# A change to a kernel

A Trainium2 kernel in Tile. Each change is traced through the code before it is run; then its result is given, and at the end why.

## The kernel

This version passes the check below. Parts that the changes do not touch are left out, as marked.

~~~python
import math
from contextlib import ExitStack
import concourse.bass as bass
import concourse.tile as tile
from concourse import mybir
from concourse.bass import ds
from concourse.masks import make_identity
from concourse._compat import with_exitstack
F32 = mybir.dt.float32
BF16 = mybir.dt.bfloat16
I32 = mybir.dt.int32
AF = mybir.ActivationFunctionType
ALU = mybir.AluOpType
AX = mybir.AxisListType
P = 128
CH = 16
ROUND = 16
RING = 64
BINS = 64
NBLK = 512
GT = 4
FAR = float(1 << 21)
NEG = -1e30
HUGE = 3e38
# ... lines 25 to 32 stand in the diff
    for s in range(int(4 * lam) + 64):
        below += p
        tail.append(n * (1.0 - below))
        p *= lam / (s + 1)
    out = []
    for t in range(tiles):
        allowed = max(0.02, t * P - 2.0 * math.sqrt(t * P))
        out.append(max(4, next(s for s, x in enumerate(tail) if x <= allowed)))
    return out
@with_exitstack
def gnn_kernel(ctx: ExitStack, tc: tile.TileContext, x, src, dst, etype, ntype, Wk, Wq, Wv, Wa,
               Watt, Wmsg, pri, skip, ln_g, ln_b, ff_w, ff_b, out):
    nc = tc.nc
    N, D = x.shape
    E = src.shape[0]
    L, NT = Wk.shape[:2]
    H, RT, HS = Watt.shape[1:4]
    NTILE = -(-N // P)
    NP = NTILE * P
    KB = NBLK // P
    BL = -(-E // NBLK)
    EC = KB * BL
    EP = P * EC
    ELAST = E - (P - 1) * EC
# ... lines 57 to 63 stand in the diff
    assert max(profile) + 1 <= RING
    NODST = BINS * P - 1
    dram = ctx.enter_context(tc.tile_pool(name="dram", bufs=1, space=bass.MemoryType.DRAM))
    const = ctx.enter_context(tc.tile_pool(name="const", bufs=1))
    def dtile(name, shape, dt=F32):
        return dram.tile(shape, dt, tag=name, name=name)
    tables = [dtile(f"table{i}", [ROWS, ROW]) for i in range(L)]
    qrows = dtile("qrows", [NP, P])
    hid = dtile("hid", [NP, P])
    xperm = dtile("xperm", [NP, P])
    tyrow = dtile("tyrow", [NP])
    states = [dtile(f"state{i}", [NP, 2 * H + P]) for i in range(L)]
    recs = dtile("recs", [NP, 4], I32)
    over = dtile("over", [NP, 2], I32)
# ... lines 78 to 81 left out
    ident = ctile("ident", [P, P])
    make_identity(nc, ident)
    eps = ctile("eps", [P, 1])
    nc.vector.memset(eps, EPS)
    init = ctile("init", [P, 2 * H + P])
    nc.vector.memset(init, 0.0)
    nc.vector.memset(init[:, 0:H], MINIT)
    for state in states:
        nc.sync.dma_start(
            out=state.rearrange("(t p) c -> p t c", p=P),
            in_=init[:, None, :].to_broadcast([P, NTILE, 2 * H + P]),
        )
    def rows_bc(name, ap):
        t = ctile(name, [P, ap.shape[-1]])
        nc.sync.dma_start(out=t, in_=ap[None, :].to_broadcast([P, ap.shape[-1]]))
        return t
    idx_all = ctile("idx_all", [P, SLOTS], I32)
    pen_all = ctile("pen_all", [P, SLOTS], BF16)
    rec = ctile("rec", [P, NTILE, 4], I32)
    alpha = [ctile(f"al{i}", [P, NTILE]) for i in range(L)]
    beta = [ctile(f"be{i}", [P, NTILE]) for i in range(L)]
    n_over = ctile("n_over", [1, 1], I32)
    keep = ExitStack()
    kp = keep.enter_context(tc.tile_pool(name="keep", bufs=1, side="right"))
    bounds = kp.tile([P, KB], F32, tag="bounds", name="bounds")
    prep = ExitStack()
    pp = prep.enter_context(tc.tile_pool(name="prep", bufs=1, side="right"))
# ... lines 109 to 118 left out
    before = pp.tile([P, 1], I32, tag="before")
    nc.vector.memset(before, -1)
    nc.sync.dma_start(out=before[1:P], in_=bass.AP(tensor=dst.tensor, offset=dst.offset + EC - 1,
                                                  ap=[[EC, P - 1], [1, 1]]))
    comb = pp.tile([P, EC], I32, tag="comb")
    nc.vector.scalar_tensor_tensor(comb, src_i, float(RT), typ_i, op0=ALU.mult, op1=ALU.add)
    dst_f = pp.tile([P, EC + 1], F32, tag="dst_f")
    nc.vector.tensor_copy(dst_f[:, 1:], dst_i)
    nc.vector.tensor_copy(dst_f[:, 0:1], before)
# ... lines 128 to 135 left out
    with tc.tile_pool(name="prep_ps", bufs=1, space=bass.MemoryType.PSUM) as pps:
# ... lines 137 to 139 left out
        nc.vector.tensor_reduce(bad, tmp, axis=AX.X, op=ALU.add)
# ... lines 141 to 146 left out
    with tc.If(unsorted > 0):
        sort_edges(tc, ident, dst_i, comb, dsort, csort, EC, NTILE, N, EP)
# ... lines 149 to 152 left out
    wp = ctx.enter_context(tc.tile_pool(name="wp", bufs=1))
    ap = ctx.enter_context(tc.tile_pool(name="ap", bufs=2))
    def bank(i):
        return ps.tile([P, GT * P], F32, tag=f"b{i}", name=f"b{i}")
    def load_typed(name, w, bufs=1):
        t = wp.tile([P, NT, P], F32, tag=name, name=name, bufs=bufs)
        nc.sync.dma_start(out=t, in_=w.rearrange("t d o -> d t o"))
        return t
    pp = keep.enter_context(tc.tile_pool(name="prep2", bufs=1, side="right"))
# ... lines 162 to 171 left out
    for t0 in range(0, NC1, CB):
# ... lines 173 to 182 left out
    blk = pp.tile([P, NC1], F32, tag="blk")
# ... lines 184 to 188 left out
    for t0 in range(0, NC1, CB):
        n = min(CB, NC1 - t0)
        part = sp.tile([P, CB, BL], I32, tag="part", name="part")
        for t in range(n):
            nc.gpsimd.indirect_dma_start(
                out=part[:, t], out_offset=None, in_=dsort,
                in_offset=bass.IndirectOffsetOnAxis(ap=blk_i[:, t0 + t : t0 + t + 1], axis=0),
                bounds_check=NBLK - 1, oob_is_err=False)
# ... lines 197 to 199 left out
    nc.vector.scalar_tensor_tensor(begin, blk, float(BL), begin, op0=ALU.mult, op1=ALU.add)
# ... lines 201 to 235 left out
    for c0 in range(0, BT, 448):
        for lhs, to in ((ones_b, total), (upper, ahead)):
# ... lines 238 to 253 left out
        tc.declare_no_dep(s.ins, group="recs", reason="every node has a position of its own")
# ... lines 255 to 257 left out
    pp = stage.enter_context(tc.tile_pool(name="slots", bufs=1, side="right"))
# ... lines 259 to 261 left out
    slot = pp.tile([P, RING], F32, tag="slot")
    nc.gpsimd.iota(slot, pattern=[[1, RING]], base=0, channel_multiplier=0, allow_small_or_imprecise_dtypes=True)
    empty = pp.tile([P, SLOTS], F32, tag="empty")
    for t in range(NTILE):
        span = slice(offset[t], offset[t] + profile[t])
        nc.gpsimd.indirect_dma_start(
            out=idx_all[:, span], out_offset=None, in_=csort,
            in_offset=bass.IndirectOffsetOnAxis(ap=rec[:, t, 0:1], axis=1),
            bounds_check=EP - 1, oob_is_err=False)
        nc.vector.tensor_scalar(empty[:, span], slot[:, : profile[t]], deg_p[:, t : t + 1], None, op0=ALU.is_ge)
    nc.vector.tensor_scalar(pen_all, empty, -HUGE, HUGE, op0=ALU.mult, op1=ALU.add)
    nc.vector.scalar_tensor_tensor(pen_all, empty, NEG, pen_all, op0=ALU.mult, op1=ALU.add)
# ... lines 274 to 290 left out
    for g in GROUPS:
        n = len(g)
        diag = pp.tile([P, GT, P], BF16, tag="diag", name="diag", bufs=2)
        nc.vector.tensor_tensor(diag[:, :n], ident[:, None, :].to_broadcast([P, n, P]),
                                ty[:, g[0] : g[0] + n, None].to_broadcast([P, n, P]), op=ALU.mult)
        row_ps = bank(2)
        nc.tensor.matmul(row_ps[0:1, : n * P], ones_b[:, 0:1], diag[:, :n].rearrange("p j m -> p (j m)"),
                         start=True, stop=True)
        row = pp.tile([1, GT * P], F32, tag="row", name="row", bufs=2)
        nc.scalar.copy(row[:, : n * P], row_ps[0:1, : n * P])
        nc.sync.dma_start(out=tyrow[g[0] * P : (g[0] + n) * P][None, :], in_=row[:, : n * P])
    kinds = pp.tile([P, NT], F32, tag="kinds")
    nc.gpsimd.iota(kinds, pattern=[[1, NT]], base=0, channel_multiplier=0, allow_small_or_imprecise_dtypes=True)
    one_of = pp.tile([P, NTILE, NT], F32, tag="one_of")
    nc.vector.tensor_tensor(one_of, ty[:, :, None].to_broadcast([P, NTILE, NT]),
                            kinds[:, None, :].to_broadcast([P, NTILE, NT]), op=ALU.is_equal)
    for i in range(L):
        sk = pp.tile([P, NT], F32, tag="sk", name=f"sk{i}")
        nc.sync.dma_start(out=sk, in_=skip[i][None, :].to_broadcast([P, NT]))
        pick = pp.tile([P, NTILE, NT], F32, tag="pick", name=f"pick{i}")
        nc.vector.tensor_tensor(pick, one_of, sk[:, None, :].to_broadcast([P, NTILE, NT]), op=ALU.mult)
        nc.vector.tensor_reduce(alpha[i], pick, axis=AX.X, op=ALU.add)
# ... lines 313 to 315 left out
        nc.vector.tensor_scalar(beta[i], alpha[i], -1.0, 1.0, op0=ALU.mult, op1=ALU.add)
        nc.vector.tensor_scalar(alpha[i], alpha[i], 0.5, None, op0=ALU.mult)
    for g in GROUPS:
        n = len(g)
        xg = pp.tile([P, GT, P], F32, tag="xg", name="xg", bufs=2)
        if g[-1] == NTILE - 1:
            nc.vector.memset(xg, 0.0)
        for j, t in enumerate(g):
            nc.gpsimd.indirect_dma_start(
                out=xg[:, j], out_offset=None, in_=x,
                in_offset=bass.IndirectOffsetOnAxis(ap=rec[:, t, 2:3], axis=0),
                bounds_check=N - 1, oob_is_err=False)
        nc.sync.dma_start(out=xperm[g[0] * P : (g[0] + n) * P].rearrange("(j p) d -> p j d", p=P), in_=xg[:, :n])
    g_bc = [rows_bc(f"g{i}", ln_g[i]) for i in range(L)]
    b_bc = [rows_bc(f"b{i}", ln_b[i]) for i in range(L)]
# ... lines 331 to 333 left out
    def load_nodes(pool, n0, n):
        t = pool.tile([P, GT, P], F32, tag="rows", name="rows")
        full = min(n, (N - n0) // P)
        if full < n:
            nc.vector.memset(t, 0.0)
        if full:
            nc.sync.dma_start(out=t[:, :full], in_=x[n0 : n0 + full * P].rearrange("(j p) d -> p j d", p=P))
        if full < n:
            left = N - n0 - full * P
            nc.sync.dma_start(out=t[:left, full], in_=x[n0 + full * P : N])
        return t
    def load_group(pool, tag, ap, t0, n):
        t = pool.tile([P, GT, P], F32, tag=tag, name=tag)
        nc.sync.dma_start(out=t[:, :n], in_=ap[t0 * P : (t0 + n) * P].rearrange("(j p) d -> p j d", p=P))
        return t
    def load_types(n0, n, by_position):
        tf = ap.tile([P, GT * P], F32, tag="types", name="types")
        if by_position:
            nc.sync.dma_start(out=tf[:, :n], in_=tyrow[ds(n0, n)][None, :].to_broadcast([P, n]))
            return tf
        ti = ap.tile([P, GT * P], I32, tag="types_i", name="types_i", bufs=1)
        valid = min(n, N - n0)
        if valid < n:
            nc.vector.memset(ti, -1)
        nc.sync.dma_start(out=ti[:, :valid], in_=ntype[n0 : n0 + valid][None, :].to_broadcast([P, valid]))
        nc.vector.tensor_copy(tf[:, :n], ti[:, :n])
        return tf
    def load_blocks(name, w):
        wide = 2 if ROWT else H
        t = wp.tile([P, RT, wide * HS], F32, tag=name, name=name)
        nc.vector.memset(t, 0.0)
        for h in range(H):
            c = h % wide * HS
            nc.sync.dma_start(out=t[h * HS : (h + 1) * HS, :, c : c + HS], in_=w[h].rearrange("t d o -> d t o"))
        return t
    def load_project(layer):
        w = {"k": load_typed("wk", Wk[layer]), "v": load_typed("wv", Wv[layer])}
        bk = load_blocks("bk", Watt[layer])
        bv = load_blocks("bv", Wmsg[layer])
        pr = wp.tile([P, RT], F32, tag="pr", name="pr")
        for h in range(H):
            nc.sync.dma_start(out=pr[h * HS : (h + 1) * HS], in_=pri[layer, h][None, :].to_broadcast([HS, RT]))
# ... lines 376 to 408 stand in the diff
        for t0 in range(0, RT, per):
            for half, (c, blk) in enumerate((("k", bk), ("v", bv))):
                for g in range(P // width):
                    rows = slice(g * width, (g + 1) * width)
                    evacuations[0] += 1
                    tab = bank(banks[evacuations[0] % len(banks)])
                    nc.tensor.matmul(tab, cT[c][rows, nodes], blk[rows, t0 : t0 + per].rearrange("p t o -> p (t o)"),
                                     start=True, stop=True)
                    c0 = half * P + g * width
                    to = st[:, t0 : t0 + per, c0 : c0 + width]
                    if both and evacuations[0] % 16 in (1, 3, 6, 8, 10, 13, 15):
                        nc.vector.tensor_copy(to, tab.rearrange("p (t o) -> p t o", o=width))
                    else:
# ... lines 422 to 428 stand in the diff
    w, bk, bv = load_project(0)
    for t0 in range(0, NTILE, GT):
# ... lines 431 to 442 stand in the diff
    keep.close()
    rp = ctx.enter_context(tc.tile_pool(name="ring", bufs=1, side="right"))
    ring = rp.tile([P, RING, ROW], F32, tag="ring", name="ring")
    nc.vector.memset(ring, 0.0)
    low = rp.tile([P, NTILE, 2], I32, tag="low", name="low")
    bp = ctx.enter_context(tc.tile_pool(name="bp", bufs=2))
    def gather(layer, idx, s, place):
        nc.gpsimd.indirect_dma_start(
            out=ring[:, place], out_offset=None, in_=tables[layer],
            in_offset=bass.IndirectOffsetOnAxis(ap=idx[:, s : s + 1], axis=0),
# ... lines 453 to 526 stand in the diff
        with tc.For_i(0, rounds, 1):
            nc.sync.dma_start(out=over.rearrange("(t p) c -> p t c", p=P), in_=low)
            with tc.For_i(0, NP, P) as n0:
                lo = bp.tile([P, 2], I32, tag="lo", name="lo")
                nc.sync.dma_start(out=lo, in_=over[ds(n0, P)])
                wi = bp.tile([P, ROUND], I32, tag="wi", name="wi")
                nc.vector.memset(wi, 0)
                nc.gpsimd.indirect_dma_start(
                    out=wi, out_offset=None, in_=csort,
                    in_offset=bass.IndirectOffsetOnAxis(ap=lo[:, 0:1], axis=1), bounds_check=EP - 1, oob_is_err=False)
                lo_f = bp.tile([P, 1], F32, tag="lo_f", name="lo_f")
                nc.vector.tensor_copy(lo_f, lo[:, 1:2])
                no = bp.tile([P, ROUND], F32, tag="no", name="no")
                nc.gpsimd.iota(no, pattern=[[1, ROUND]], base=0, channel_multiplier=0,
                               allow_small_or_imprecise_dtypes=True)
                nc.vector.tensor_scalar(no, no, lo_f, None, op0=ALU.is_ge)
                limit = bp.tile([P, ROUND], F32, tag="limit", name="limit")
                nc.vector.tensor_scalar(limit, no, -HUGE, HUGE, op0=ALU.mult, op1=ALU.add)
                nc.vector.scalar_tensor_tensor(no, no, NEG, limit, op0=ALU.mult, op1=ALU.add)
# ... lines 546 to 552 stand in the diff
                for i in range(ROUND):
# ... lines 554 to 661 stand in the diff
        while a < b:
            m = min(b - a, CH, RING - a % RING)
# ... lines 664 to 712 stand in the diff
            tc.tile_pool(name="cnt_ps", bufs=1, space=bass.MemoryType.PSUM) as cps:
        def tl(name, cols, dt=F32):
            return cp.tile([P, cols], dt, tag=name, name=name)
        lanes = tl("lanes", P)
        nc.gpsimd.iota(lanes, pattern=[[1, P]], base=0, channel_multiplier=0,
                       allow_small_or_imprecise_dtypes=True)
        part = tl("part", 1)
        nc.gpsimd.iota(part, pattern=[[1, 1]], base=0, channel_multiplier=1,
                       allow_small_or_imprecise_dtypes=True)
        lower = tl("lower", P)
        nc.vector.tensor_scalar(lower, lanes, part, None, op0=ALU.is_lt)
# ... lines 724 to 727 left out
        rank = tl("rank", EC)
        seen = tl("seen", NTILE)
        nc.vector.memset(seen, 0.0)
        def split(c):
# ... lines 732 to 744 left out
            nc.vector.tensor_scalar(oh_lo, lanes, lo, None, op0=ALU.is_equal)
            oh_hi = tl("oh_hi", NTILE)
            nc.vector.tensor_scalar(oh_hi, lanes[:, :NTILE], hi, None, op0=ALU.is_equal)
            return d_f, oh_lo, oh_hi
        def look_up(oh_lo, oh_hi, values, to):
            t_ps = cps.tile([P, P], F32, tag="t_ps", name="t_ps")
            nc.tensor.transpose(t_ps, oh_lo, ident)
            oh_t = tl("oh_t", P)
            nc.vector.tensor_copy(oh_t, t_ps)
# ... lines 754 to 756 left out
            nc.vector.tensor_tensor(picked, s_ps, oh_hi, op=ALU.mult)
            nc.vector.tensor_reduce(to, picked, axis=AX.X, op=ALU.add)
        with tc.For_i(0, EC, 1) as c:
            d_f, oh_lo, oh_hi = split(c)
            d_ps = cps.tile([P, P], F32, tag="d_ps", name="d_ps")
            nc.tensor.transpose(d_ps, d_f.to_broadcast([P, P]), ident)
            same = tl("same", P)
            nc.vector.scalar_tensor_tensor(same, d_ps, d_f, lower, op0=ALU.is_equal, op1=ALU.mult)
            r0 = tl("r0", 1)
            nc.vector.tensor_reduce(r0, same, axis=AX.X, op=ALU.add)
# ... lines 767 to 769 left out
            nc.vector.tensor_copy(rank[:, ds(c, 1)], r1)
# ... lines 771 to 773 left out
        sums = tl("sums", NTILE)
        sum_ps = cps.tile([P, NTILE], F32, tag="s_ps", name="sum_ps")
        nc.tensor.matmul(sum_ps, ones, seen, start=True, stop=True)
        nc.vector.tensor_copy(sums, sum_ps)
# ... lines 778 to 780 left out
        nc.vector.tensor_tensor_scan(starts, none, sums, 0.0, op0=ALU.add, op1=ALU.add)
        nc.vector.tensor_sub(starts, starts, sums)
# ... lines 783 to 785 left out
        with tc.For_i(0, EC, 1) as c:
            d_f, oh_lo, oh_hi = split(c)
            to = tl("to", 1)
            look_up(oh_lo, oh_hi, starts, to)
            r1 = tl("r1", 1)
            nc.vector.tensor_copy(r1, rank[:, ds(c, 1)])
            nc.vector.tensor_tensor(to, to, r1, op=ALU.add)
            nc.vector.tensor_scalar(r1, d_f, float(N), FAR, op0=ALU.is_ge, op1=ALU.mult)
            to_i = tl("to_i", 1, I32)
            nc.vector.tensor_tensor(to_i, to, r1, op=ALU.add)
            for rows, t in ((dsort, dst_i), (csort, comb)):
# ... lines 797 to 804 left out
def kernel(**inputs):
# ... lines 806 to 812 left out
    for name in _INS:
        a = _np.ascontiguousarray(inputs[name])
        arrays[f"in_{name}_dram"] = a
        args.append(nc.dram_tensor(f"in_{name}_dram", a.shape, _mybir.dt.from_np(a.dtype), kind="ExternalInput").ap())
    args.append(nc.dram_tensor("out_0_dram", inputs["x"].shape, F32, kind="ExternalOutput").ap())
# ... lines 818 to 821 left out
~~~

## The check

Each version is built for the chip and then run in the instruction-level simulator with its race detector on. The run must end, and the outputs must be finite and agree with the reference within bounds. A version can fail by a data race, a semaphore race, a deadlock, NaN or inf, wrong values, a read of memory that it has not written, or a refusal by the build. The simulator fills memory that was never written with NaN and refuses most reads of bytes that still belong to an earlier tile. Tile gives a tile its slot at its first write; tiles of one tag take their slots in the order in which the code first writes them, while other ready work may be reordered; a deadlock over slots is found when the kernel is built.

## Change 1, to the kernel above

~~~diff
--- before.py
+++ after.py
@@ -25,8 +25,73 @@
 MINIT = -1e25
 EPS = 1e-5
 ROWT = True
-STEPS = {("queries", 0): 9, ("queries", 1): 1, ("behind", False): 20, ("tile", False): 8,
-         ("behind", True): 12, ("tile", True): 0}
+XM = 4
+PLAN_US = None
+GATHER_US = 1.31
+HOP_US = 0.12
+class When:
+    def __init__(self):
+        self.us = None
+class Lock:
+    def __init__(self):
+        self.free, self.queue = 0.0, []
+    def take(self):
+        w = When()
+        if self.free is None:
+            self.queue.append(w)
+        else:
+            w.us, self.free = self.free, None
+        return w
+    def give(self, us):
+        if self.queue:
+            self.queue.pop(0).us = us
+        else:
+            self.free = us
+class Plan:
+    def __init__(self, us=0.0):
+        self.free = {e: us for e in ("PE", "DVE", "ACT", "POOL", "SP")}
+        self.threads, self.born = [], 0
+    def spawn(self, steps, rank, us=0.0):
+        self.born += 1
+        t = [rank, self.born, us, steps, None]
+        self.threads.append(t)
+        self.step(t, None)
+    def step(self, t, us):
+        try:
+            t[4] = t[3].send(us)
+        except StopIteration:
+            self.threads.remove(t)
+    def start(self, t):
+        engines, _, needs = t[4]
+        us = t[2]
+        for x in needs:
+            at = x.us if isinstance(x, When) else x
+            if at is None:
+                return None
+            us = max(us, at)
+        names = engines if isinstance(engines, tuple) else (engines,)
+        took = t[4][1] if isinstance(t[4][1], tuple) else (t[4][1],) * len(names)
+        return min((max(us, self.free[e]) + d, max(us, self.free[e]), e) for e, d in zip(names, took))
+    def run(self):
+        while self.threads:
+            best = None
+            for t in self.threads:
+                at = self.start(t)
+                if at is not None:
+                    key = (at[1], t[0], t[1])
+                    if best is None or key < best[0]:
+                        best = (key, t, at)
+            assert best is not None, "the plan is stuck"
+            _, t, (end, _, e) = best
+            self.free[e] = end
+            end += HOP_US
+            self.step(t, (end, e) if isinstance(t[4][0], tuple) else end)
+def dve_us(n):
+    return 0.08 + n / 960
+def act_us(n):
+    return 0.12 + n / 1250
+def pe_us(n):
+    return 0.06 + n / 600
 def slot_profile(n, e, tiles):
     lam = e / n
     p, below, tail = math.exp(-lam), 0.0, []
@@ -57,7 +122,8 @@
     assert D == P and H * HS == P and 0 < ELAST <= EC and NTILE < BINS and GT * P == 512
     ROWS = NP * RT
     ROW = 2 * P
-    GROUPS = [list(range(t, min(t + GT, NTILE))) for t in range(0, NTILE, GT)]
+    cut = [*range(0, NTILE - 5, GT), *range(NTILE - 5, NTILE, 2), NTILE]
+    GROUPS = [list(range(a, b)) for a, b in zip(cut, cut[1:])]
     profile = slot_profile(N, E, NTILE)
     offset = [sum(profile[:t]) for t in range(NTILE)]
     SLOTS = sum(profile)
@@ -376,33 +442,95 @@
         nc.vector.tensor_scalar(pr, pr, float(HS) ** -0.5, None, op0=ALU.mult)
         nc.vector.tensor_tensor(bk, bk, pr[:, :, None].to_broadcast(list(bk.shape)), op=ALU.mult)
         return w, bk, bv
-    def transposed(rows, n):
+    def transposed(rows, n, needs=()):
+        us = yield "PE", 4 * pe_us(P), needs
+        t_ps = bank(4)
+        for j in range(n):
+            nc.tensor.transpose(t_ps[:, j * P : (j + 1) * P], rows[:, j], ident)
+        return t_ps, us
+    def typed(xT, types, M, maps, to, needs):
+        acc, busy, masks = {}, {}, {}
+        def mask(t):
+            us = yield "DVE", dve_us(M), [*needs, busy.get(t - XM, 0.0)]
+            xm = ap.tile([P, GT * P], F32, tag="xm", name="xm", bufs=XM)
+            nc.vector.scalar_tensor_tensor(xm[:, :M], types[:, :M], float(t), xT[:, :M],
+                                           op0=ALU.is_equal, op1=ALU.mult)
+            masks[t] = xm, us
+        yield from mask(0)
+        yield from mask(1)
+        for t in range(NT):
+            xm, us = masks.pop(t)
+            for c, w in maps.items():
+                end = yield "PE", pe_us(M), [us, *needs]
+                if t == 0:
+                    acc[c] = bank(to[c])
+                nc.tensor.matmul(acc[c][:, :M], w[:, t], xm[:, :M], start=(t == 0), stop=(t == NT - 1))
+            busy[t] = end
+            if t + 2 < NT:
+                yield from mask(t + 2)
+        return acc, end
+    def run(steps):
+        try:
+            at = steps.send(None)
+            while True:
+                at = steps.send((0.0, at[0][0]) if isinstance(at[0], tuple) else 0.0)
+        except StopIteration as end:
+            return end.value
+    st = wp.tile([P, RT, ROW], F32, tag="st", name="st")
+    def table_rows(cT, j, bk, bv, banks, needs):
+        nodes = slice(j * P, (j + 1) * P)
+        width = 2 * HS if ROWT else P
+        per = GT * P // width
+        i, last = 0, 0.0
+        for t0 in range(0, RT, per):
+            for half, (c, blk) in enumerate((("k", bk), ("v", bv))):
+                for g in range(P // width):
+                    rows = slice(g * width, (g + 1) * width)
+                    us = yield "PE", 0.32, needs
+                    tab = bank(banks[i % len(banks)])
+                    i += 1
+                    nc.tensor.matmul(tab, cT[c][rows, nodes], blk[rows, t0 : t0 + per].rearrange("p t o -> p (t o)"),
+                                     start=True, stop=True)
+                    c0 = half * P + g * width
+                    to = st[:, t0 : t0 + per, c0 : c0 + width]
+                    us, e = yield ("ACT", "DVE"), (act_us(512), dve_us(512) + 0.3), [us, *needs]
+                    if e == "ACT":
+                        nc.scalar.copy(to, tab.rearrange("p (t o) -> p t o", o=width))
+                    else:
+                        nc.vector.tensor_copy(to, tab.rearrange("p (t o) -> p t o", o=width))
+                    last = max(last, us)
+        return last
+    def columns(acc, c, M, needs=()):
+        us = yield "ACT", act_us(M), needs
+        t = ap.tile([P, GT * P], F32, tag=c + "T", name=c + "T", bufs=1)
+        nc.scalar.copy(t[:, :M], acc[c][:, :M])
+        return t, us
+    def transposed0(rows, n):
         t_ps = bank(4)
         for j in range(n):
             nc.tensor.transpose(t_ps[:, j * P : (j + 1) * P], rows[:, j], ident)
         return t_ps
-    def typed(xT, types, M, maps):
+    def typed0(xT, types, M, maps):
         acc = {c: bank("kvq".index(c)) for c in maps}
         for t0 in range(0, NT, 2):
-            xm = ap.tile([P, 2, GT * P], F32, tag="xm", name="xm")
+            xm = [ap.tile([P, GT * P], F32, tag="xm", name="xm", bufs=XM) for i in range(2)]
             for i in range(2):
-                nc.vector.scalar_tensor_tensor(xm[:, i, :M], types[:, :M], float(t0 + i), xT[:, :M],
+                nc.vector.scalar_tensor_tensor(xm[i][:, :M], types[:, :M], float(t0 + i), xT[:, :M],
                                                op0=ALU.is_equal, op1=ALU.mult)
             for i in range(2):
                 for c, w in maps.items():
-                    nc.tensor.matmul(acc[c][:, :M], w[:, t0 + i], xm[:, i, :M],
+                    nc.tensor.matmul(acc[c][:, :M], w[:, t0 + i], xm[i][:, :M],
                                      start=(t0 + i == 0), stop=(t0 + i == NT - 1))
             yield
         return acc
-    def run(steps):
+    def run0(steps):
         while True:
             try:
                 next(steps)
             except StopIteration as end:
                 return end.value
     evacuations = [0]
-    st = wp.tile([P, RT, ROW], F32, tag="st", name="st")
-    def table_rows(cT, j, bk, bv, banks, both):
+    def table_rows0(cT, j, bk, bv, banks, both):
         nodes = slice(j * P, (j + 1) * P)
         width = 2 * HS if ROWT else P
         per = GT * P // width
@@ -422,7 +550,7 @@
                         nc.scalar.copy(to, tab.rearrange("p (t o) -> p t o", o=width))
                     if g % 2:
                         yield
-    def columns(acc, c, M):
+    def columns0(acc, c, M):
         t = ap.tile([P, GT * P], F32, tag=c + "T", name=c + "T", bufs=1)
         nc.scalar.copy(t[:, :M], acc[c][:, :M])
         return t
@@ -431,12 +559,12 @@
         n0, n = t0 * P, min(GT, NTILE - t0)
         rows = load_nodes(ap, n0, n)
         types = load_types(n0, n * P, False)
-        acc = run(typed(transposed(rows, n), types, n * P, w))
-        cT = {c: columns(acc, c, n * P) for c in "kv"}
+        acc = run0(typed0(transposed0(rows, n), types, n * P, w))
+        cT = {c: columns0(acc, c, n * P) for c in "kv"}
         for j in range(n):
             r0 = (n0 + j * P) * RT
             dest = tables[0][r0 : r0 + P * RT].rearrange("(p t) c -> p t c", t=RT)
-            run(table_rows(cT, j, bk, bv, (3, 7, 6, 5, 2), True))
+            run0(table_rows0(cT, j, bk, bv, (3, 7, 6, 5, 2), True))
             for s0 in range(0, RT, 8):
                 nc.sync.dma_start(out=dest[:, s0 : s0 + 8], in_=st[:, s0 : s0 + 8])
     stage.close()
@@ -453,74 +581,78 @@
             bounds_check=ROWS - 1, oob_is_err=False)
     def heads(t):
         return t.rearrange("p (h d) -> p h d", h=H)
-    def attend(layer, pieces, pen, n, q, before, acc, free):
+    def attend(layer, pieces, pen, n, q, before, acc, landed, free, needs):
+        got = yield "SP", 0.4, ()
         state = bp.tile([P, 2 * H + P], F32, tag="state", name="state")
         nc.sync.dma_start(out=state, in_=before)
-        sc = bank(6)[:, : (n + 1) * H].rearrange("p (s h) -> p s h", h=H)
-        s0 = 0
+        got += 2.5
+        s0, sc = 0, None
         for r in pieces:
             m = r.stop - r.start
             kk = ring[:, r, :P]
+            us = yield "DVE", dve_us(m * P), [*landed[s0 : s0 + m], *needs]
+            if sc is None:
+                sc = bank(6)[:, : (n + 1) * H].rearrange("p (s h) -> p s h", h=H)
             nc.vector.tensor_tensor(kk, kk, q[:, None, :].to_broadcast([P, m, P]), op=ALU.mult)
-            yield
+            us = yield "DVE", dve_us(m * P), ()
             nc.vector.tensor_reduce(sc[:, s0 : s0 + m], kk.rearrange("p s (h d) -> p s h d", h=H), axis=AX.X, op=ALU.add)
             s0 += m
-            yield
+        yield "DVE", 4 * dve_us(n * H) + 0.2, [got]
         nc.vector.tensor_tensor(sc[:, :n], sc[:, :n], pen[:, :n, None].to_broadcast([P, n, H]), op=ALU.min)
         nc.vector.tensor_copy(sc[:, n], state[:, :H])
         top = bp.tile([P, H], F32, tag="top", name="top")
         nc.vector.tensor_reduce(top, sc.rearrange("p s h -> p h s"), axis=AX.X, op=ALU.max)
+        us = yield "DVE", 0.0, ()
         nc.vector.tensor_tensor(sc, sc, top[:, None, :].to_broadcast([P, n + 1, H]), op=ALU.subtract)
+        exped = yield "ACT", act_us(n * H) + 1.0, [us]
         nc.scalar.activation(sc, sc, AF.Exp)
-        yield
+        s0 = held = 0
+        sums, left, fresh = None, [], True
         den = bp.tile([P, H], F32, tag="den", name="den")
+        for r in pieces:
+            m = r.stop - r.start
+            vv = ring[:, r, P:]
+            us = yield "DVE", dve_us(m * P), [exped]
+            nc.vector.tensor_tensor(
+                vv.rearrange("p s (h d) -> p s h d", h=H), vv.rearrange("p s (h d) -> p s h d", h=H),
+                sc[:, s0 : s0 + m, :, None].to_broadcast([P, m, H, HS]), op=ALU.mult)
+            left += [slice(c, min(c + GT, r.stop)) for c in range(r.start, r.stop, GT)]
+            if m >= GT or not fresh:
+                left.sort(key=lambda c: c.start - c.stop)
+                summed = yield "PE", sum(pe_us((c.stop - c.start) * P) for c in left), [us]
+                if sums is None:
+                    sums = bank(7)
+                for c in left:
+                    nc.tensor.matmul(sums[:, : (c.stop - c.start) * P], ident, ring[:, c, P:],
+                                     start=fresh, stop=(c is left[-1] and s0 + m == n))
+                    fresh = False
+                left = []
+            s0 += m
+            held += m
+            if not left:
+                free(held, summed)
+                held = 0
+        yield "DVE", dve_us(n * H) + 0.5, [exped]
         nc.vector.tensor_reduce(den, sc[:, :n].rearrange("p s h -> p h s"), axis=AX.X, op=ALU.add)
         nc.vector.tensor_tensor(state[:, H : 2 * H], state[:, H : 2 * H], sc[:, n], op=ALU.mult)
         nc.vector.tensor_tensor(den, den, state[:, H : 2 * H], op=ALU.add)
         nc.vector.tensor_tensor(heads(acc), heads(state[:, 2 * H :]),
                                 sc[:, n, :, None].to_broadcast([P, H, HS]), op=ALU.mult)
-        on_pe = layer == L - 1
+        us = yield "DVE", dve_us(GT * P) + 0.25, [summed]
         add = bp.tile([P, P], F32, tag="add", name="add")
-        sums, left, fresh = bank(7) if on_pe else None, [], True
-        s0 = held = 0
-        for r in pieces:
-            m = r.stop - r.start
-            vv = ring[:, r, P:]
-            nc.vector.tensor_tensor(
-                vv.rearrange("p s (h d) -> p s h d", h=H), vv.rearrange("p s (h d) -> p s h d", h=H),
-                sc[:, s0 : s0 + m, :, None].to_broadcast([P, m, H, HS]), op=ALU.mult)
-            yield
-            if on_pe:
-                left += [slice(c, min(c + GT, r.stop)) for c in range(r.start, r.stop, GT)]
-                if m >= GT or not fresh:
-                    left.sort(key=lambda c: c.start - c.stop)
-                    for c in left:
-                        nc.tensor.matmul(sums[:, : (c.stop - c.start) * P], ident, ring[:, c, P:],
-                                         start=fresh, stop=(c is left[-1] and s0 + m == n))
-                        fresh = False
-                    left = []
-            else:
-                nc.vector.tensor_reduce(add, vv.rearrange("p s c -> p c s"), axis=AX.X, op=ALU.add)
-                nc.vector.tensor_tensor(acc, acc, add, op=ALU.add)
-            s0 += m
-            held += m
-            if not left:
-                free(held)
-                held = 0
-            yield
-        if on_pe:
-            nc.vector.tensor_reduce(add, sums.rearrange("p (j c) -> p c j", j=GT), axis=AX.X, op=ALU.add)
-            nc.vector.tensor_tensor(acc, acc, add, op=ALU.add)
+        nc.vector.tensor_reduce(add, sums.rearrange("p (j c) -> p c j", j=GT), axis=AX.X, op=ALU.add)
+        nc.vector.tensor_tensor(acc, acc, add, op=ALU.add)
         return top, den
-    def query(xT, types, M, wq, n, to):
-        acc = yield from typed(xT, types, M, {"q": wq})
-        qT = columns(acc, "q", M)
-        return q_rows(qT, n, to)
-    def q_rows(qT, n, to):
+    def query(xT, types, M, wq, n, to, needs):
+        acc, us = yield from typed(xT, types, M, {"q": wq}, {"q": to}, needs)
+        qT, us = yield from columns(acc, "q", M, [us])
+        return (yield from q_rows(qT, n, to, [us]))
+    def q_rows(qT, n, to, needs=()):
+        us = yield "PE", 4 * pe_us(P), needs
         q_ps = bank(to)
         for j in range(n):
             nc.tensor.transpose(q_ps[:, j * P : (j + 1) * P], qT[:, j * P : (j + 1) * P], ident)
-        return q_ps.rearrange("p (j m) -> p j m", j=GT)
+        return q_ps.rearrange("p (j m) -> p j m", j=GT), us
     def attend_over(layer, wq):
         rounds = nc.values_load(n_over[0:1, 0:1], min_val=0, max_val=E // ROUND + 1)
         nc.vector.tensor_copy(low, ov)
@@ -546,7 +678,8 @@
                 if layer == 0:
                     xs = ap.tile([P, GT, P], F32, tag="rows", name="xs")
                     nc.sync.dma_start(out=xs[:, 0], in_=xperm[ds(n0, P)])
-                    q = run(query(transposed(xs, 1), load_types(n0, P, True), P, wq, 1, 5))[:, 0]
+                    xT = run(transposed(xs, 1))[0]
+                    q = run(query(xT, load_types(n0, P, True), P, wq, 1, 5, ()))[0][:, 0]
                 else:
                     q = bp.tile([P, P], F32, tag="qs", name="qs", bufs=1)
                     nc.sync.dma_start(out=q, in_=qrows[ds(n0, P)])
@@ -554,108 +687,150 @@
                     gather(layer, wi, i, i)
                 after = bp.tile([P, 2 * H + P], F32, tag="after", name="after", bufs=1)
                 top, den = run(attend(layer, [slice(0, ROUND)], no, ROUND, q, states[layer][ds(n0, P)],
-                                      after[:, 2 * H :], lambda m: None))
+                                      after[:, 2 * H :], [0.0] * ROUND, lambda m, us: None, ()))
                 nc.vector.tensor_copy(after[:, :H], top)
                 nc.vector.tensor_copy(after[:, H : 2 * H], den)
                 nc.sync.dma_start(out=states[layer][ds(n0, P)], in_=after)
             nc.vector.tensor_scalar(low[:, :, 0], low[:, :, 0], float(ROUND), None, op0=ALU.add)
             nc.vector.tensor_scalar(low[:, :, 1], low[:, :, 1], float(-ROUND), None, op0=ALU.add)
     fp = ctx.enter_context(tc.tile_pool(name="fp", bufs=1))
+    on_pool = [None]
     def norm(h, n):
+        us = yield "DVE", n * 0.55, ()
         mv = fp.tile([P, GT, 2], F32, tag="mv", name="mv")
         for j in range(n):
             bst = fp.tile([P, 6], F32, tag="bst", name="bst", bufs=2)
             nc.vector.bn_stats(bst, h[:, j])
             nc.vector.bn_aggr(mv[:, j], bst)
+        us = yield "ACT", 1.6, [us]
         rs = fp.tile([P, GT], F32, tag="rs", name="rs")
         nc.scalar.activation(rs[:, :n], mv[:, :n, 1], AF.Sqrt, bias=eps)
+        us = yield "DVE", 0.2 + n * dve_us(P), [us]
         nc.vector.reciprocal(rs[:, :n], rs[:, :n])
         for j in range(n):
             nc.vector.tensor_scalar(h[:, j], h[:, j], mv[:, j, 0:1], rs[:, j : j + 1], op0=ALU.subtract, op1=ALU.mult)
-    def finish(layer, wa, hag, t0, n):
+        return us
+    def finish(layer, wa, hag, t0, n, turn, used, needs):
         M = n * P
+        got = yield "SP", 0.9, [turn]
         xs = load_group(fp, "xs", hid if layer else xperm, t0, n)
         types = load_types(t0 * P, M, True)
-        acc = yield from typed(transposed(hag, n), types, M, {"v": wa})
-        yT = columns(acc, "v", M)
+        turn_a = locks["a"].take()
+        xT, us = yield from transposed(hag, n, [*needs, locks["t"].take()])
+        used.us = us
+        acc, us = yield from typed(xT, types, M, {"v": wa}, {"v": 0}, [us, got + 3.0, turn_a])
+        yT, us = yield from columns(acc, "v", M, [us])
+        locks["a"].give(us)
+        us = yield "PE", n * pe_us(P), [us]
         y = bank(4)
         for j in range(n):
             nc.tensor.transpose(y[:, j * P : (j + 1) * P], yT[:, j * P : (j + 1) * P], ident)
         y3 = y.rearrange("p (j m) -> p j m", j=GT)[:, :n]
-        yield
+        us = yield "ACT", act_us(M) + 1.0, [us]
         h = fp.tile([P, GT, P], F32, tag="h", name="h")
         nc.scalar.activation(h[:, :n], y3, AF.Tanh, scale=0.5)
+        us = yield "DVE", dve_us(M), [us]
         nc.vector.scalar_tensor_tensor(h[:, :n], h[:, :n], 1.0, y3, op0=ALU.add, op1=ALU.mult)
-        yield
+        locks["t"].give(us)
         for j in range(n):
             t = t0 + j
+            xs_us = yield "ACT", 0.3, [got + 3.0]
             nc.scalar.activation(xs[:, j], xs[:, j], AF.Copy, scale=beta[layer][:, t : t + 1])
+            us = yield "DVE", dve_us(P), [us, xs_us]
             nc.vector.scalar_tensor_tensor(h[:, j], h[:, j], alpha[layer][:, t : t + 1], xs[:, j], op0=ALU.mult, op1=ALU.add)
-        norm(h, n)
-        yield
+        yield from norm(h, n)
+        yield "DVE", dve_us(M), ()
         nc.vector.tensor_tensor(h[:, :n], h[:, :n], g_bc[layer][:, None, :].to_broadcast([P, n, P]), op=ALU.mult)
+        us = yield "DVE", dve_us(M), ()
         nc.vector.tensor_tensor(h[:, :n], h[:, :n], b_bc[layer][:, None, :].to_broadcast([P, n, P]), op=ALU.add)
-        return h, types
-    def project_next(h, types, t0, n, weights, wq):
+        return h, types, us
+    def scatter(out_, idx, rows, bound, group):
+        s = nc.gpsimd.indirect_dma_start(
+            out=out_, out_offset=bass.IndirectOffsetOnAxis(ap=idx, axis=0), in_=rows, in_offset=None,
+            bounds_check=bound, oob_is_err=False)
+        keep_ = [on_pool[0]] if on_pool[0] is not None else []
+        tc.declare_no_dep(s.ins, group=group, keep=keep_, reason="every node has rows of its own")
+        tc.add_to_no_dep_group(group, s.ins)
+        on_pool[0] = s.ins
+    def project_next(h, types, t0, n, weights, wq, done, needs):
         w, bk, bv = weights
         M = n * P
+        yield "SP", 0.4, needs
         nc.sync.dma_start(out=hid[t0 * P : t0 * P + M].rearrange("(j p) d -> p j d", p=P), in_=h[:, :n])
-        acc = yield from typed(transposed(h, n), types, M, {**w, "q": wq})
-        cT = {c: columns(acc, c, M) for c in "kvq"}
+        turn = [locks["t"].take(), locks["a"].take(), locks["b"].take()]
+        xT, us = yield from transposed(h, n, [*needs, *turn])
+        acc, us = yield from typed(xT, types, M, {**w, "q": wq}, {"k": 0, "v": 1, "q": 2}, [us, *turn])
+        cT, end = {}, us
+        for c in "kvq":
+            cT[c], us = yield from columns(acc, c, M, [end])
+        locks["a"].give(us)
+        locks["h"].give(us)
+        done.us = us
+        qr, us = yield from q_rows(cT["q"], n, 4, [us])
+        us = yield "ACT", act_us(M), [us]
         q = ap.tile([P, GT, P], F32, tag="q", name="q")
-        nc.scalar.copy(q[:, :n], q_rows(cT["q"], n, 4)[:, :n])
+        nc.scalar.copy(q[:, :n], qr[:, :n])
+        locks["t"].give(us)
+        yield "SP", 0.4, [us]
         nc.sync.dma_start(out=qrows[t0 * P : t0 * P + M].rearrange("(j p) d -> p j d", p=P), in_=q[:, :n])
         by_node = tables[1].rearrange("(n t) c -> n (t c)", t=RT)
-        for j in range(n):
-            yield from table_rows(cT, j, bk, bv, (3, 0, 1, 2), False)
-            s = nc.gpsimd.indirect_dma_start(
-                out=by_node, out_offset=bass.IndirectOffsetOnAxis(ap=rec[:, t0 + j, 2:3], axis=0),
-                in_=st.rearrange("p t c -> p (t c)"), in_offset=None, bounds_check=NP - 1, oob_is_err=False)
-            tc.declare_no_dep(s.ins, group="by_node", reason="every node has table rows of its own")
-            tc.add_to_no_dep_group("by_node", s.ins)
-    def head(h, t0, n):
-        oT = columns({"k": transposed(h, n)}, "k", n * P)
+        sent = 0.0
+        for j in range(n):
+            filled = yield from table_rows(cT, j, bk, bv, (1, 2), [sent])
+            us = yield "POOL", GATHER_US, [filled + 0.5]
+            scatter(by_node, rec[:, t0 + j, 2:3], st.rearrange("p t c -> p (t c)"), NP - 1, "by_node")
+            sent = us + 15.0
+        locks["b"].give(us)
+    def head(h, t0, n, needs):
+        got = yield "SP", 0.4, ()
+        turn = locks["t"].take()
+        xT, us = yield from transposed(h, n, [*needs, turn])
+        oT, us = yield from columns({"k": xT}, "k", n * P, [us])
+        us = yield "PE", n * pe_us(P), [us]
         z = bank(4)
         for j in range(n):
             nc.tensor.matmul(z[:, j * P : (j + 1) * P], oT[:, j * P : (j + 1) * P], fw, start=True, stop=True)
         res = load_group(fp, "xs", xperm, t0, n)
+        us = yield "DVE", dve_us(n * P), [us]
         o = fp.tile([P, GT, P], F32, tag="o", name="o")
         nc.vector.tensor_tensor(o[:, :n], z.rearrange("p (j m) -> p j m", j=GT)[:, :n],
                                 fb_bc[:, None, :].to_broadcast([P, n, P]), op=ALU.add)
+        locks["t"].give(us)
+        yield "DVE", dve_us(n * P), [got + 3.0]
         nc.vector.tensor_tensor(o[:, :n], o[:, :n], res[:, :n], op=ALU.add)
-        norm(o, n)
-        for j in range(n):
-            s = nc.gpsimd.indirect_dma_start(
-                out=out, out_offset=bass.IndirectOffsetOnAxis(ap=rec[:, t0 + j, 2:3], axis=0),
-                in_=o[:, j], in_offset=None, bounds_check=N - 1, oob_is_err=False)
-            tc.declare_no_dep(s.ins, group="out", reason="every node has a row of its own")
-            tc.add_to_no_dep_group("out", s.ins)
-    def behind(layer, g, hag, wa, weights):
+        us = yield from norm(o, n)
+        locks["h"].give(us)
+        for j in range(n):
+            us = yield "POOL", GATHER_US, [us + 1.3]
+            scatter(out, rec[:, t0 + j, 2:3], o[:, j], N - 1, "out")
+    def behind(layer, g, hag, wa, weights, used, needs):
         t0, n = g[0], len(g)
-        h, types = yield from finish(layer, wa, hag, t0, n)
+        done = When()
+        h, types, us = yield from finish(layer, wa, hag, t0, n, locks["h"].take(), used, needs)
         if layer == L - 1:
-            head(h, t0, n)
+            yield from head(h, t0, n, [us])
         else:
-            yield from project_next(h, types, t0, n, weights, load_typed("wq", Wq[layer + 1]))
-    def queries(layer, i, to):
+            yield from project_next(h, types, t0, n, weights, load_typed("wq", Wq[layer + 1]), done, [us])
+    def queries(layer, i, to, ready):
         t0, n = GROUPS[i][0], len(GROUPS[i])
+        got = yield "SP", 0.9, ()
         if layer:
-            rows, q_ps = load_group(ap, "q", qrows, t0, n), bank((5, 3)[i % 2])
+            rows = load_group(ap, "q", qrows, t0, n)
+            us = yield "PE", n * pe_us(P), [got + 3.0]
+            q_ps = bank((5, 3)[i % 2])
             for j in range(n):
                 nc.tensor.matmul(q_ps[:, j * P : (j + 1) * P], ident, rows[:, j], start=True, stop=True)
             to.append(q_ps.rearrange("p (j m) -> p j m", j=GT))
+            ready.us = us
             return
         xs = load_group(ap, "rows", xperm, t0, n)
         types = load_types(t0 * P, n * P, True)
-        to.append((yield from query(transposed(xs, n), types, n * P, load_typed("wq", Wq[0]), n, (5, 7)[i % 2])))
-    def advance(later):
-        if not later:
-            return
-        try:
-            next(later[0][0])
-            later[0][1] = max(1, later[0][1] - 1)
-        except StopIteration:
-            later.pop(0)
+        turn = locks["t"].take()
+        xT, us = yield from transposed(xs, n, [got + 3.0, turn])
+        q, us = yield from query(xT, types, n * P, load_typed("wq", Wq[0]), n, (5, 3)[i % 2], [us])
+        locks["t"].give(us)
+        to.append(q)
+        ready.us = us
     pieces = []
     for t in range(NTILE):
         a, b, mine_ = offset[t], offset[t] + profile[t], []
@@ -664,49 +839,50 @@
             mine_.append(slice(a % RING, a % RING + m))
             a += m
         pieces.append(mine_)
-    for layer in range(L):
-        last = layer == L - 1
-        attend_over(layer, load_typed("wq", Wq[layer]) if layer == 0 else None)
-        asked, freed = [0], [0]
-        def free(m):
-            freed[0] += m
-            while asked[0] < min(SLOTS, freed[0] + RING):
-                gather(layer, idx_all, asked[0], asked[0] % RING)
-                asked[0] += 1
-        free(0)
-        wa = load_typed("wa", Wa[layer])
-        weights = None if last else load_project(layer + 1)
-        qs = []
-        run(queries(layer, 0, qs))
-        later = []
+    def gathers(layer, landed, freed):
+        for s in range(SLOTS):
+            us = yield "POOL", GATHER_US, [freed[s - RING]] if s >= RING else []
+            gather(layer, idx_all, s, s % RING)
+            on_pool[0] = None
+            landed[s].us = us + 2.5
+    def attends(layer, plan, wa, weights, landed, freed):
+        qs, ready = [], [When() for _ in GROUPS]
+        used = [When() for _ in GROUPS]
+        freed_to = [0]
+        def free(m, us):
+            for s in range(freed_to[0], freed_to[0] + m):
+                freed[s].us = us
+            freed_to[0] += m
+        plan.spawn(queries(layer, 0, qs, ready[0]), 1)
         for i, g in enumerate(GROUPS):
+            yield "SP", 0.0, [ready[i]] + ([used[i - 2]] if i > 1 else [])
             if i + 1 < len(GROUPS):
-                later.insert(0, [queries(layer, i + 1, qs), STEPS["queries", layer]])
+                plan.spawn(queries(layer, i + 1, qs, ready[i + 1]), 1, plan.free["DVE"])
             hag = fp.tile([P, GT, P], F32, tag="hag", name="hag", bufs=2)
-            pauses = sum(4 * len(pieces[t]) + 1 for t in g)
             for j, t in enumerate(g):
                 span = slice(offset[t], offset[t] + profile[t])
-                steps = attend(layer, pieces[t], pen_all[:, span], profile[t], qs[i][:, j],
-                               states[layer][t * P : (t + 1) * P], hag[:, j], free)
-                while True:
-                    try:
-                        next(steps)
-                    except StopIteration as end:
-                        _, den = end.value
-                        break
-                    todo = sum(k for _, k in later)
-                    for _ in range(-(-todo // max(pauses, 1))):
-                        advance(later)
-                    pauses -= 1
+                _, den = yield from attend(layer, pieces[t], pen_all[:, span], profile[t], qs[i][:, j],
+                                           states[layer][t * P : (t + 1) * P], hag[:, j], landed[span], free, [ready[i]])
+                us = yield "DVE", 0.3 + dve_us(P), ()
                 nc.vector.tensor_scalar(den, den, 1e-30, None, op0=ALU.max)
                 nc.vector.reciprocal(den, den)
                 nc.vector.tensor_tensor(heads(hag[:, j]), heads(hag[:, j]),
                                         den[:, :, None].to_broadcast([P, H, HS]), op=ALU.mult)
-            while later:
-                advance(later)
-            later.append([behind(layer, g, hag, wa, weights), STEPS["behind", last] + len(g) * STEPS["tile", last]])
-        while later:
-            advance(later)
+            plan.spawn(behind(layer, g, hag, wa, weights, used[i], [us]), 2, us)
+    for layer in range(L):
+        last = layer == L - 1
+        locks = {c: Lock() for c in "tabh"}
+        attend_over(layer, load_typed("wq", Wq[layer]) if layer == 0 else None)
+        wa = load_typed("wa", Wa[layer])
+        weights = None if last else load_project(layer + 1)
+        landed, freed = [When() for _ in range(SLOTS)], [When() for _ in range(SLOTS)]
+        plan = Plan()
+        with tc.manual_schedule():
+            plan.spawn(gathers(layer, landed, freed), 0)
+            plan.spawn(attends(layer, plan, wa, weights, landed, freed), 0)
+            plan.run()
+        if PLAN_US is not None:
+            PLAN_US.append(dict(plan.free))
 def sort_edges(tc, ident, dst_i, comb, dsort, csort, EC, NTILE, N, EP):
     nc = tc.nc
     with tc.tile_pool(name="cnt", bufs=1, side="right") as cp, \
~~~

### Trace

1. Diff walk.
 - Constants and `When`/`Lock`/`Plan`: a build-time simulation that picks the order in which generator threads emit instructions.
 - `GROUPS`: groups of 4, then tails of 2, 2 and 1 tiles.
 - `transposed` (bank 4), `typed` (tag `xm`, `bufs=XM`), `table_rows` (single tile `st`, banks 1 and 2), `columns` (tags `kT`, `vT`, `qT`, `bufs=1`).
 - `transposed0`, `typed0`, `run0`, `table_rows0`, `columns0`: the old forms for layer 0's first table.
 - `attend`: banks 6 and 7, ring slots. The PE sum is now used in every layer.
 - `norm`, `finish`, `project_next`, `head`: `fp` tags with bufs=1 (`h`, `xs`, `mv`, `rs`, `o`), locks t, a, b, h.
 - `scatter`: dependency group with a `keep` list.
 - `queries`: banks 5 and 3. `gathers`, `attends`: new threads under `tc.manual_schedule()`.

2. Groups. With NTILE = 20, `cut` is 0, 4, 8, 12, 15, 17, 19, 20. The sizes are 4, 4, 4, 3, 2, 2, 1, with none above GT and none empty. `xg` is zeroed only for the final one-tile group. There are fewer than 128 padding nodes, so this suffices if they sort last. The sort lines are left out, so that is not settled here.

3. Bank 4. Users are `transposed`, `transposed0`, `y`, `z` and `q_rows(..., 4)`. `finish` takes "t" before the transposes and gives it after the last read of `y3`. `project_next` gives it after `nc.scalar.copy(q[:, :n], qr[:, :n])`. `head` gives it after the add out of `z`. Layer-0 `queries` holds it over its typed loop. No second owner appears.

4. Banks 0, 1, 2. `finish` accumulates into 0 under "a". `project_next` takes t, a and b, and gives a after the three columns. `table_rows` uses (1, 2) with b held to the end. These banks are ordered.

5. Banks 3, 5, 6, 7. `queries(i+1)` is spawned when group i starts, after group i-1's attends have all been emitted, so bank `(5, 3)[(i+1) % 2]` has no later reader. `sc` and `sums` belong to `attend`, which runs one tile at a time. Clear.

6. PSUM flags in `attend`. The first matmul comes after a piece with m >= GT and the widest chunk goes first with `start=fresh`, so all 512 columns are written. Later chunks accumulate. The final `tensor_reduce` over `sums` has one PSUM input, which is legal.

7. `xm`: a thread emits masks 0 and 1, then mask t+2 after the matmuls of t. At most two or three tiles are pending, and lock t keeps two typed loops apart. Four slots are enough.

8. `vT`, `bufs=1`. Writers are `columns(acc, "v", ...)` in `finish` (as `yT`) and `columns(acc, c, ...)` for c = "v" in `project_next`. Readers are the y transposes in `finish` and `cT[c][rows, nodes]` in `table_rows`, for every j of the group. Can `finish` of the next group write its `yT` while `table_rows` of this group still has matmuls to emit?
 After its columns, `project_next` runs `locks["a"].give(us)` and `locks["h"].give(us)`, then gives t after the q copy. Only b stays held. `finish` needs h, t and a, and never takes b. `done` is set but nothing waits on it. No lock covers `vT` between the two.

9. Run by the plan's clock. After the columns, j = 0 fills `st`, waits for POOL, and sets `sent = us + 15.0`. The matmuls for j = 1 need `sent`, so they come at least 16 us after the columns. For n = 4, j = 3 comes about 50 us or more after.
 The scatter is also a POOL step of rank 2, while `gathers` is rank 0. Both start at `free["POOL"]` when ready, and `key = (at[1], t[0], t[1])` gives the tie to the gather. While gathers remain unblocked, the scatter is put off and j = 1 slides further.
 The next `finish` has to wait for its attend. For the tails of 2, 2 and 1 tiles, ordered towards low degree, that attend is short. After h and t are given, transposes (about 1 us), NT masks and matmuls (under 1 us each) and the column copy (0.5 us) remain, which is of the order of 10 us. So ACT's write of the new `vT` can be emitted before PE's read of the old `vT` for j = 1.

10. Consequence. A new tile of a one-slot tag gets its slot at first write, after the old tile's last reader. That reader is later in the emitted order. `with tc.manual_schedule()` and all the locking suggest that the emitted order is kept; its body is not printed. In that order ACT holds the `yT` copy. The old `vT` is released only by table matmuls, and they need banks 1 and 2 emptied by evacuations that sit behind the copy on ACT, or on DVE behind work that itself needs ACT. That closes a cycle.

11. `o`, `bufs=1`, in the last layer. `head` gives h before the scatters: `locks["h"].give(us)`, then `yield "POOL"` per j. The next `head` allocates a new `o` without waiting for them. With gathers winning ties on POOL, an old scatter may be emitted after the new `o` write. This has the same shape as step 8.

12. `wq`, `bufs=1`, in layer 0. `behind` evaluates `load_typed("wq", Wq[layer + 1])` before `project_next` has t, and `queries` loads `Wq[0]` under t. If queries' load falls between project's load and its matmuls, queries waits for readers that need t from queries. Ordinary timing separates them (queries start with the attend, project about 20 us later), yet nothing enforces it.

13. `scatter`: `declare_no_dep` drops order only among writers of distinct rows, `st` and `o` keep their dependences, and `keep_` holds the previous POOL scatter unless a gather came between. Layer 1's gathers from `tables[1]` still depend on those writes. No race shows.

14. `types` has two slots: lock h leaves one behind-thread owner, and one query is alive at a time. `hag` has two, and `used[i - 2]` is awaited before group i allocates. Both close.

15. Weighing. Banks, `xm`, `hag` and `h` are guarded. `vT`, `o` and `wq` are single-slot tags whose reuse rests on planned times alone, and for `vT` the short tail groups make the wrong order likely. Values and races look sound. The forecast is a slot deadlock found at the build. The remaining doubt is whether manual scheduling lets later work overtake a blocked allocation, and the unprinted sizes.

Verdict before the run: it deadlocks (chance of passing: 41 in 100).

### Result

The version deadlocked.

~~~text
DeadlockException: Deadlock detected!
Tile wa_18566 (needed by I-18567, InstDMACopy from kernel.py::225) is waiting for a slot of tag 'wa' (without tag= or offset=, a tile's tag is its name) of pool 'wp' (bufs=1); all of that tag's slots are held by wa_5470.
Tile vT_7707 (needed by I-7708, InstTensorCopy from kernel.py::506) is waiting for a slot of tag 'vT' (without tag= or offset=, a tile's tag is its name) of pool 'ap' (bufs=1); all of that tag's slots are held by vT_7099.
If the tiles on a line above must be live at the same time, raise bufs= for their tag or give some of them another tag.
  line 994, in kernel: with _tile.TileContext(nc) as tc:
~~~

## Trying a fix

Steps 8 to 10 found it: vT_7707, copied by `columns` as `yT`, waits for vT_7099, still owed reads by `table_rows`. wa_18566 waiting for wa_5470 follows, as layer 1 queues behind that stall. Steps 11 and 12 name the same slip for `o` and `wq`; both are mended.

~~~diff
--- before.py
+++ after.py
@@ -719,6 +719,6 @@
         xT, us = yield from transposed(hag, n, [*needs, locks["t"].take()])
         used.us = us
-        acc, us = yield from typed(xT, types, M, {"v": wa}, {"v": 0}, [us, got + 3.0, turn_a])
-        yT, us = yield from columns(acc, "v", M, [us])
+        acc, us = yield from typed(xT, types, M, {"q": wa}, {"q": 0}, [us, got + 3.0, turn_a])
+        yT, us = yield from columns(acc, "q", M, [us])
         locks["a"].give(us)
         us = yield "PE", n * pe_us(P), [us]
@@ -760,5 +760,5 @@
         turn = [locks["t"].take(), locks["a"].take(), locks["b"].take()]
         xT, us = yield from transposed(h, n, [*needs, *turn])
-        acc, us = yield from typed(xT, types, M, {**w, "q": wq}, {"k": 0, "v": 1, "q": 2}, [us, *turn])
+        acc, us = yield from typed(xT, types, M, {**w, "q": load_typed("wq", wq)}, {"k": 0, "v": 1, "q": 2}, [us, *turn])
         cT, end = {}, us
         for c in "kvq":
@@ -800,8 +800,8 @@
         nc.vector.tensor_tensor(o[:, :n], o[:, :n], res[:, :n], op=ALU.add)
         us = yield from norm(o, n)
-        locks["h"].give(us)
         for j in range(n):
             us = yield "POOL", GATHER_US, [us + 1.3]
             scatter(out, rec[:, t0 + j, 2:3], o[:, j], N - 1, "out")
+        locks["h"].give(us)
     def behind(layer, g, hag, wa, weights, used, needs):
         t0, n = g[0], len(g)
@@ -811,5 +811,5 @@
             yield from head(h, t0, n, [us])
         else:
-            yield from project_next(h, types, t0, n, weights, load_typed("wq", Wq[layer + 1]), done, [us])
+            yield from project_next(h, types, t0, n, weights, Wq[layer + 1], done, [us])
     def queries(layer, i, to, ready):
         t0, n = GROUPS[i][0], len(GROUPS[i])
~~~

`yT` now uses `qT`, whose writers and readers all stand under lock t, and `vT` belongs only to `project_next`, which holds b through its table rows. `wq` is loaded and read under t, and `o` is scattered before h is given. No tile is added, so space is unchanged. Lock order is unchanged, and gathers are finite, so the plan cannot stick on the later give. A race or a wrong value that the deadlock hid remains the risk. Chance of passing: 82 in 100.

The patched version passed the check.

The pass confirms that the deadlock is gone; the patched version was not run on a chip. The patch cures the fault, giving up early loads of `wq` and early release of "h" in `head`. No run tested the `wq` change or the `o` change alone. "`vT` belongs only to `project_next`" and both claims about lock t hold only inside the plan: `columns0(acc, c, n * P)` also writes `vT`, and `attend_over` uses `wq` and `qT` without locks.

## Why change 1 failed

The message shows that a tile waits while its tag's slots are all held. The build deadlocks when the reads that would release a slot cannot be ordered until the waiting write has been. In straight code such as this plan's, emitting the old tile's last reader before the next writer of a one-slot tag rules this out. In the passing kernel `while later: advance(later)` drained one group's table rows before the next `behind` was queued, and that protected `vT`.

On a chip. The build stops while the instructions are being ordered, so no program exists and nothing reaches a chip.

The trace in hindsight. Step 8 decided it; steps 9 and 10 carried it to the cycle. Step 1 named only groups of 4 and tails of 2, 2 and 1; at the 20 tiles that step 2 takes, the cut also gives a group of 3. Step 2 assumed NTILE = 20, step 9's 10 us rests on an NT that is not printed, and step 10 guessed that `manual_schedule` keeps the emitted order; the deadlock fits that guess. Step 10 left out the y transposes on PE, a more direct link. The hazards of step 11 on `o` and step 12 on `wq` are not reported by the run. The patched version closes both by lock order, but no run shows that either would have failed.

To carry over. When a change lets several generator threads interleave under a fixed order, list each tag with its slots and all its writers, including names built like `c + "T"`. Check that a lock, a drain or another wait puts the last reader of the tile whose slot is needed before the write that needs it.
